# Two GroupNorm self-attention layers with residuals over four images

A Trainium2 kernel in raw Bass, and a series of changes to it. Each change is traced through the code, then its result is given.

Each of the eight units (two layers times B = 4 images, with HALF = 512, N = 1024 and TILES = 8) goes through GroupNorm, q/k/v projections, row maxima, exponentials, weighted values, a division by the denominators and a residual add into `slot(unit + B)` of `xs`. After a start-up for units 0 and 1, the tensor engine issues its matmuls in windows: window w runs `scores` and `values` of unit w, finishes unit w - 1, projects unit w + 2 and computes the score tiles for the row maxima of units w + 1 and w + 2. The scalar engine does the exponentials and most PSUM evacuation, vector does statistics, maxima and reciprocals, gpsimd sums the probability tiles and takes roots, and sync moves data. PSUM is full: two `ps_scores` buffers and `ps_max` of two banks each, and `ps_attn` and `ps_misc` of one bank each. Only counting semaphores order the five queues.

## The inputs

The reference program's inputs, by name, type and shape:

~~~text
x: float32 [4, 64, 32, 32]
L0_conv_norm_w: float32 [64]
L0_conv_norm_b: float32 [64]
L0_conv_Wq: float32 [64, 64]
L0_conv_bq: float32 [64]
L0_conv_Wk: float32 [64, 64]
L0_conv_bk: float32 [64]
L0_conv_Wv: float32 [64, 64]
L0_conv_bv: float32 [64]
L0_conv_Wo: float32 [64, 64]
L0_conv_bo: float32 [64]
L1_conv_gamma: float32 [64]
L1_conv_beta: float32 [64]
L1_conv_wq: float32 [64, 64]
L1_conv_bq: float32 [64]
L1_conv_wk: float32 [64, 64]
L1_conv_bk: float32 [64]
L1_conv_wv: float32 [64, 64]
L1_conv_bv: float32 [64]
L1_conv_wo: float32 [64, 64]
L1_conv_bo: float32 [64]
~~~

## The kernel

This version passes the check below.

~~~python
from contextlib import ExitStack
import concourse.bass as bass
from concourse import mybir
ALU = mybir.AluOpType
ACT = mybir.ActivationFunctionType
AX = mybir.AxisListType
F32 = mybir.dt.float32
F32R = mybir.dt.float32r
P = 128
C = P // 2
WA = WB = 0
WQ, WK = WA, WA + C
NORM_W, NORM_B, BIAS_QK = P, P + 1, P + 2
VAL_T = P + 3
OUT_W = VAL_T + P
BIAS_O, BIAS_V = OUT_W + P, OUT_W + P + 1
LAYER_COLS = OUT_W + P + 2
EPS = (1e-5, 1e-6)
LAYERS = 2
RING = 3
LEAD = 2
EARLY = 3
CHUNKS = 4
def attention_pair(nc, x, layer_params, consts, out):
    B, _, HALF = x.shape
    N = 2 * HALF
    TILES = N // P
    UNITS = LAYERS * B
    ADDS = TILES - 1
    SCALE = float(C) ** -0.5
    JS = HALF // P
    GN = 7
    STATS = 6
    IN_PLACE = list(range(32))
    PAIRED = [lane ^ 1 for lane in IN_PLACE]
    with ExitStack() as ctx:
        def sb(name, shape, dt=F32):
            return ctx.enter_context(nc.sbuf_tensor(name, shape, dt))
        def psum(name, shape):
            return ctx.enter_context(nc.psum_tensor(name, shape, F32))
        def sem(name):
            return ctx.enter_context(nc.semaphore(name))
        xs = sb("xs", [P, (LAYERS + 1) * B * HALF])
        layer = [sb(f"layer{n}", [P, LAYER_COLS]) for n in range(LAYERS)]
        wvo = [sb(f"wvo{n}", [P, P]) for n in range(LAYERS)]
        out_const = [sb(f"out_const{n}", [P, 1]) for n in range(LAYERS)]
        bias_q = [sb(f"bias_q{n}", [P, 1]) for n in range(LAYERS)]
        bias_k = [sb(f"bias_k{n}", [P, 1]) for n in range(LAYERS)]
        ident = sb("ident", [P, P])
        ones = sb("ones", [P, C])
        ones_r = sb("ones_r", [P, P], F32R)
        minus_half = sb("minus_half", [P, 1])
        stats = sb("stats", [P, 4 * STATS])
        group = sb("group", [P, 2])
        neg_mean = sb("neg_mean", [P, 1])
        var_eps = sb("var_eps", [P, 1])
        rstd = sb("rstd", [P, 1])
        gain = sb("gain", [P, 1])
        shift = sb("shift", [P, 1])
        h = sb("h", [P, HALF])
        q_hi = [sb(f"q_hi{b}", [P, HALF], F32R) for b in range(RING)]
        q_lo = [sb(f"q_lo{b}", [P, HALF], F32R) for b in range(RING)]
        keys = [sb(f"keys{b}", [P, 2 * N], F32R) for b in range(RING)]
        q_row = [sb(f"q_row{b}", [P, HALF], F32R) for b in range(2)]
        vals = [sb(f"vals{b}", [P, HALF]) for b in range(RING)]
        neg_part = [sb(f"neg_part{b}", [P, 2 * TILES]) for b in range(2)]
        neg_max = [sb(f"neg_max{b}", [P, TILES]) for b in range(2)]
        max_rows = sb("max_rows", [TILES, P], F32R)
        probs = [sb(f"probs{t}", [P, N]) for t in range(TILES)]
        prob_sum = [sb(f"prob_sum{b}", [P, N]) for b in range(2)]
        attn = [sb(f"attn{b}", [P, HALF]) for b in range(2)]
        den = sb("den", [P, HALF])
        rden = sb("rden", [P, HALF])
        ps_scores = [psum(f"ps_scores{b}", [P, N]) for b in range(2)]
        ps_max = psum("ps_max", [P, N])
        ps_attn = psum("ps_attn", [P, HALF])
        ps_misc = psum("ps_misc", [P, HALF])
        x_in = [sem(f"x_in{b}") for b in range(B)]
        params_in = [sem(f"params_in{n}") for n in range(LAYERS)]
        consts_in = sem("consts_in")
        ones_set = sem("ones_set")
        half_set = sem("half_set")
        ones_r_set = sem("ones_r_set")
        wvo_zero = sem("wvo_zero")
        rows_zero = sem("rows_zero")
        biases_set = sem("biases_set")
        setup_mm = sem("setup_mm")
        setup_done = sem("setup_done")
        gn_step = sem("gn_step")
        var_ready = sem("var_ready")
        rstd_ready = sem("rstd_ready")
        h_ready = sem("h_ready")
        proj_mm = sem("proj_mm")
        q_hi_done = sem("q_hi_done")
        k_hi_done = sem("k_hi_done")
        q_lo_done = sem("q_lo_done")
        k_lo_done = sem("k_lo_done")
        v_mm = sem("v_mm")
        v_copied = sem("v_copied")
        x_biased = sem("x_biased")
        full_done = sem("full_done")
        k_hi_swapped = [sem(f"k_hi_swapped{b}") for b in range(RING)]
        k_lo_swapped = [sem(f"k_lo_swapped{b}") for b in range(RING)]
        max_mm = sem("max_mm")
        max_done = sem("max_done")
        max_ready = sem("max_ready")
        max_turned = sem("max_turned")
        max_staged = sem("max_staged")
        row_in = [sem(f"row_in{b}") for b in range(2)]
        scores_mm = sem("scores_mm")
        exp_done = sem("exp_done")
        pv_mm = sem("pv_mm")
        added = sem("added")
        late_added = sem("late_added")
        den_mm = sem("den_mm")
        den_copied = sem("den_copied")
        attn_copied = sem("attn_copied")
        rden_done = sem("rden_done")
        normed = sem("normed")
        final_done = sem("final_done")
        last_normed = sem("last_normed")
        last_final = sem("last_final")
        stored = sem("stored")
        full_q, full_k = attn
        LAST = UNITS - 1
        LATE = prob_sum[(LAST + 1) % 2]
        def slot(unit):
            return slice(unit * HALF, (unit + 1) * HALF)
        def chunk(c):
            return slice(c * HALF // CHUNKS, (c + 1) * HALF // CHUNKS)
        def last_half(part):
            at = (LAST + B) * HALF + part * HALF // 2
            return slice(at, at + HALF // 2)
        def halves():
            return (slice(0, HALF), slice(HALF, N))
        def last_swap(unit):
            return 32 * (unit // RING + 1)
        def last_row(unit):
            return 16 * (unit // 2 + 1)
        block = ctx.enter_context(nc.Block())
        @block.sync
        def _(sp):
            for b in range(B):
                sp.dma_start(xs[:, slot(b)], x[b]).then_inc(x_in[b], 16)
            def swap_k_hi(u):
                t = keys[u % RING]
                sp.wait_ge(k_hi_done, u + 1)
                sp.dma_start(t[0:C, N:N + HALF].bitcast(F32), t[C:P, 0:HALF].bitcast(F32)).then_inc(k_hi_swapped[u % RING], 16)
                sp.dma_start(t[C:P, N:N + HALF].bitcast(F32), t[0:C, 0:HALF].bitcast(F32)).then_inc(k_hi_swapped[u % RING], 16)
            def swap_k_lo(u):
                t = keys[u % RING]
                sp.wait_ge(k_lo_done, u + 1)
                sp.dma_start(t[0:C, N + HALF:2 * N].bitcast(F32), t[C:P, HALF:N].bitcast(F32)).then_inc(k_lo_swapped[u % RING], 16)
                sp.dma_start(t[C:P, N + HALF:2 * N].bitcast(F32), t[0:C, HALF:N].bitcast(F32)).then_inc(k_lo_swapped[u % RING], 16)
            def place_rows(u):
                sp.wait_ge(max_staged, u + 1)
                if u < 2:
                    sp.wait_ge(rows_zero, u + 1)
                rows = q_row[u % 2][0:P:C, :].bitcast(F32).rearrange("p (t n) -> p t n", t=JS)
                sp.dma_start(rows, max_rows[:, :].bitcast(F32)).then_inc(row_in[u % 2], 16)
            def store(image):
                unit = UNITS - B + image
                sp.wait_ge(final_done, unit + 1)
                sp.dma_start(out[image], xs[:, slot(unit + B)]).then_inc(stored, 16)
            swap_k_hi(0)
            swap_k_lo(0)
            swap_k_hi(1)
            place_rows(0)
            swap_k_lo(1)
            for w in range(UNITS):
                if w + 2 < UNITS:
                    swap_k_hi(w + 2)
                    swap_k_lo(w + 2)
                if w + 1 < UNITS:
                    place_rows(w + 1)
                if w > B:
                    store(w - 1 - B)
            sp.wait_ge(last_final, 1)
            sp.dma_start(out[B - 1, :, 0:HALF // 2], xs[:, last_half(0)]).then_inc(stored, 16)
            sp.wait_ge(stored, 16 * (B + 1))
        @block.gpsimd
        def _(pool):
            pool.memset(ones[:, :], 1.0).then_inc(ones_set, 1)
            pool.memset(minus_half[:, :], -0.5).then_inc(half_set, 1)
            for n in range(LAYERS):
                pool.memset(wvo[n][:, :], 0.0).then_inc(wvo_zero, 1)
            pool.memset(ones_r[:, :].bitcast(F32), 1.0).then_inc(ones_r_set, 1)
            def root(u):
                pool.wait_ge(var_ready, u + 1)
                pool.tensor_tensor(rstd[:, :], var_eps[:, :], minus_half[:, :], ALU.pow).then_inc(rstd_ready, 1)
            def add(u, t):
                pool.wait_ge(exp_done, TILES * u + t + 1)
                if t == 1:
                    if u >= 2:
                        pool.wait_ge(den_mm, u - 1)
                    first = probs[0]
                else:
                    pool.wait_ge(added, ADDS * u + t - 1)
                    first = prob_sum[u % 2]
                pool.tensor_tensor(prob_sum[u % 2][:, :], first[:, :], probs[t][:, :], ALU.add).then_inc(added, 1)
            def finish(u):
                pool.wait_ge(rden_done, CHUNKS * (u + 1))
                pool.wait_ge(attn_copied, u + 1)
                a = attn[u % 2]
                pool.tensor_tensor(a[:, :], a[:, :], rden[:, :], ALU.mult).then_inc(normed, 1)
                pool.wait_ge(normed, u + 1)
                pool.wait_ge(x_biased, u + 1)
                pool.tensor_tensor(xs[:, slot(u + B)], a[:, :], xs[:, slot(u)], ALU.add).then_inc(final_done, 1)
            def lows(u):
                pool.wait_ge(q_hi_done, u + 1)
                pool.wait_ge(full_done, 2 * u + 1)
                pool.tensor_tensor(q_lo[u][:, :], full_q[:, :], q_hi[u][:, :].bitcast(F32),
                                   ALU.subtract).then_inc(q_lo_done, 1)
                pool.wait_ge(k_hi_done, u + 1)
                pool.wait_ge(full_done, 2 * u + 2)
                pool.tensor_tensor(keys[u][:, HALF:N], full_k[:, :], keys[u][:, 0:HALF].bitcast(F32),
                                   ALU.subtract).then_inc(k_lo_done, 1)
            pool.wait_ge(half_set, 1)
            root(0)
            for b in range(2):
                pool.memset(q_row[b][:, :].bitcast(F32), 0.0).then_inc(rows_zero, 1)
            root(1)
            lows(0)
            lows(1)
            root(2)
            for w in range(UNITS):
                for t in range(1, TILES if w < LAST else EARLY):
                    if t == 4 and 0 < w < LAST - 1:
                        finish(w - 1)
                    if t == TILES - 1 and w + 3 < UNITS:
                        root(w + 3)
                    add(w, t)
        @block.scalar
        def _(act):
            for n in range(LAYERS):
                act.dma_start(layer[n][:, :], layer_params[n]).then_inc(params_in[n], 16)
            act.dma_start(ident[:, :], consts[:, 0:P]).then_inc(consts_in, 16)
            def spread_biases(n):
                act.wait_ge(params_in[n], 16)
                for rows in (slice(0, C), slice(C, P)):
                    act.activation(bias_q[n][rows, :], layer[n][0:C, BIAS_QK:BIAS_QK + 1], ACT.Copy)
                    mm = act.activation(bias_k[n][rows, :], layer[n][C:P, BIAS_QK:BIAS_QK + 1], ACT.Copy)
                mm.then_inc(biases_set, 1)
            def apply_norm(u):
                act.wait_ge(gn_step, GN * u + 7)
                if u:
                    act.wait_ge(v_mm, u)
                act.activation(h[:, :], xs[:, slot(u)], ACT.Identity, bias=shift[:, :],
                               scale=gain[:, :]).then_inc(h_ready, 1)
            def high_q(u):
                act.wait_ge(biases_set, u // B + 1)
                act.wait_ge(proj_mm, u + 1)
                act.activation(q_hi[u % RING][:, 0:HALF], ps_scores[0][:, 0:HALF], ACT.Identity,
                               bias=bias_q[u // B][:, :]).then_inc(q_hi_done, 1)
            def high_k(u):
                act.activation(keys[u % RING][:, 0:HALF], ps_scores[0][:, HALF:N], ACT.Identity,
                               bias=bias_k[u // B][:, :]).then_inc(k_hi_done, 1)
            def copy_v(u):
                act.wait_ge(v_mm, u + 1)
                act.activation(vals[u % RING][:, :], ps_misc[:, :], ACT.Copy).then_inc(v_copied, 1)
            def bias_x(u):
                act.wait_ge(setup_done, u // B + 1)
                act.wait_ge(h_ready, u + 1)
                act.activation(xs[:, slot(u)], xs[:, slot(u)], ACT.Identity,
                               bias=out_const[u // B][:, :]).then_inc(x_biased, 1)
            def stage_max(u):
                if u:
                    act.wait_ge(row_in[(u - 1) % 2], last_row(u - 1))
                act.wait_ge(max_turned, u + 1)
                act.activation(max_rows[:, :], ps_misc[0:TILES, 0:P], ACT.Copy).then_inc(max_staged, 1)
            def exp(u, t):
                act.wait_ge(scores_mm, TILES * u + t + 1)
                if u:
                    act.wait_ge(pv_mm, TILES * (u - 1) + t + 1)
                    act.wait_ge(added, ADDS * (u - 1) + max(t, 1))
                act.activation(probs[t][:, :], ps_scores[t % 2][:, :], ACT.Exp, scale=SCALE).then_inc(exp_done, 1)
            def copy_den(u):
                act.wait_ge(den_mm, u + 1)
                if u:
                    act.wait_ge(rden_done, CHUNKS * u)
                act.activation(den[:, :], ps_misc[:, :], ACT.Copy).then_inc(den_copied, 1)
            def copy_attn(u):
                act.wait_ge(pv_mm, TILES * (u + 1))
                if u >= 2:
                    act.wait_ge(normed, u - 1)
                else:
                    act.wait_ge(k_lo_done, 2)
                act.activation(attn[u % 2][:, :], ps_attn[:, :], ACT.Copy).then_inc(attn_copied, 1)
            def full(u):
                act.wait_ge(q_hi_done, u + 1)
                if u:
                    act.wait_ge(q_lo_done, u)
                act.activation(full_q[:, :], ps_scores[0][:, 0:HALF], ACT.Identity,
                               bias=bias_q[u // B][:, :]).then_inc(full_done, 1)
                if u:
                    act.wait_ge(k_lo_done, u)
                act.activation(full_k[:, :], ps_scores[0][:, HALF:N], ACT.Identity,
                               bias=bias_k[u // B][:, :]).then_inc(full_done, 1)
            def setup(n):
                act.wait_ge(setup_mm, n + 1)
                act.wait_ge(wvo_zero, n + 1)
                for half in range(2):
                    rows = slice(half * C, half * C + C)
                    act.activation(wvo[n][rows, half * C:half * C + C], ps_attn[rows, 0:C], ACT.Copy)
                act.activation(out_const[n][:, :], ps_attn[:, C:C + 1], ACT.Identity,
                               bias=layer[n][:, BIAS_O:BIAS_O + 1]).then_inc(setup_done, 1)
            def affine(u):
                p = layer[u // B]
                act.wait_ge(rstd_ready, u + 1)
                act.activation(gain[:, :], rstd[:, :], ACT.Copy,
                               scale=p[:, NORM_W:NORM_W + 1]).then_inc(gn_step, 1)
                act.wait_ge(gn_step, GN * u + 6)
                act.activation(shift[:, :], neg_mean[:, :], ACT.Identity, scale=gain[:, :],
                               bias=p[:, NORM_B:NORM_B + 1]).then_inc(gn_step, 1)
            spread_biases(0)
            setup(0)
            apply_norm(0)
            act.wait_ge(proj_mm, 1)
            high_k(0)
            full(0)
            affine(1)
            apply_norm(1)
            copy_v(0)
            high_q(1)
            high_k(1)
            full(1)
            copy_v(1)
            bias_x(0)
            bias_x(1)
            spread_biases(1)
            stage_max(0)
            setup(1)
            for w in range(UNITS):
                prep = w + 2 < UNITS
                exp(w, 0)
                exp(w, 1)
                if w:
                    copy_attn(w - 1)
                    copy_den(w - 1)
                if prep:
                    apply_norm(w + 2)
                exp(w, 2)
                exp(w, 3)
                if prep:
                    high_q(w + 2)
                    high_k(w + 2)
                    copy_v(w + 2)
                exp(w, 4)
                exp(w, 5)
                if prep:
                    bias_x(w + 2)
                if w + 1 < UNITS:
                    stage_max(w + 1)
                exp(w, 6)
                exp(w, 7)
            copy_attn(LAST)
            act.wait_ge(last_final, 2)
            act.dma_start(out[B - 1, :, HALF // 2:HALF], xs[:, last_half(1)]).then_inc(stored, 16)
        @block.vector
        def _(dve):
            def gn_group(u):
                base = GN * u
                if u:
                    dve.wait_ge(gn_step, base)
                    dve.wait_ge(rstd_ready, u)
                dve.bn_stats(stats[:, 0:STATS], xs[:, slot(u)]).then_inc(gn_step, 1)
                dve.wait_ge(gn_step, base + 1)
                dve.stream_shuffle(stats[:, STATS:2 * STATS], stats[:, 0:STATS], PAIRED).then_inc(gn_step, 1)
                dve.wait_ge(gn_step, base + 2)
                dve.stream_shuffle(stats[0:C, 2 * STATS:4 * STATS], stats[C:P, 0:2 * STATS], IN_PLACE)
                dve.stream_shuffle(stats[C:P, 2 * STATS:4 * STATS], stats[0:C, 0:2 * STATS], IN_PLACE).then_inc(gn_step, 1)
                dve.wait_ge(gn_step, base + 3)
                dve.bn_aggr(group[:, :], stats[:, :]).then_inc(gn_step, 1)
                dve.wait_ge(gn_step, base + 4)
                dve.tensor_scalar(var_eps[:, :], group[:, 1:2], EPS[u // B], None, ALU.add).then_inc(var_ready, 1)
                dve.tensor_scalar(neg_mean[:, :], group[:, 0:1], -1.0, None, ALU.mult).then_inc(gn_step, 1)
            def gn_affine(u):
                base = GN * u
                p = layer[u // B]
                dve.wait_ge(rstd_ready, u + 1)
                if u:
                    dve.wait_ge(h_ready, u)
                dve.tensor_scalar(gain[:, :], rstd[:, :], p[:, NORM_W:NORM_W + 1], None, ALU.mult).then_inc(gn_step, 1)
                dve.wait_ge(gn_step, base + 6)
                dve.tensor_scalar(shift[:, :], neg_mean[:, :], gain[:, :], p[:, NORM_B:NORM_B + 1],
                                  ALU.mult, ALU.add).then_inc(gn_step, 1)
            def low_q(u):
                dve.wait_ge(q_hi_done, u + 1)
                dve.scalar_tensor_tensor(out=q_lo[u % RING][:, :], in0=ps_scores[0][:, 0:HALF],
                                         scalar=bias_q[u // B][:, :],
                                         in1=q_hi[u % RING][:, 0:HALF].bitcast(F32),
                                         op0=ALU.add, op1=ALU.subtract).then_inc(q_lo_done, 1)
            def low_k(u):
                dve.wait_ge(k_hi_done, u + 1)
                dve.scalar_tensor_tensor(out=keys[u % RING][:, HALF:N], in0=ps_scores[0][:, HALF:N],
                                         scalar=bias_k[u // B][:, :],
                                         in1=keys[u % RING][:, 0:HALF].bitcast(F32),
                                         op0=ALU.add, op1=ALU.subtract).then_inc(k_lo_done, 1)
            def row_max(u, t, ps=ps_max):
                block_, j = divmod(t, JS)
                at = block_ * TILES + j
                dve.wait_ge(max_mm, TILES * u + t + 1)
                dve.tensor_reduce(neg_part[u % 2][:, at:at + JS + 1:JS],
                                  ps[:, :].rearrange("p (h n) -> p h n", h=2), AX.X, ALU.max,
                                  negate=True).then_inc(max_done, 1)
                if t == TILES - 1:
                    dve.wait_ge(max_done, TILES * (u + 1))
                    if u >= 2:
                        dve.wait_ge(max_turned, u - 1)
                    dve.tensor_reduce(neg_max[u % 2][:, :],
                                      neg_part[u % 2][:, :].rearrange("p (b t) -> p t b", b=2), AX.X,
                                      ALU.min).then_inc(max_ready, 1)
            def reciprocal(u, c):
                if c == 0:
                    dve.wait_ge(den_copied, u + 1)
                    if u:
                        dve.wait_ge(normed, u)
                dve.reciprocal(rden[:, chunk(c)], den[:, chunk(c)]).then_inc(rden_done, 1)
            def finish(u):
                a = attn[u % 2]
                dve.wait_ge(attn_copied, u + 1)
                dve.wait_ge(rden_done, CHUNKS * (u + 1))
                dve.tensor_tensor(a[:, :], a[:, :], rden[:, :], ALU.mult).then_inc(normed, 1)
                dve.wait_ge(normed, u + 1)
                dve.wait_ge(x_biased, u + 1)
                dve.tensor_tensor(xs[:, slot(u + B)], a[:, :], xs[:, slot(u)], ALU.add).then_inc(final_done, 1)
            def add_late(t):
                dve.wait_ge(exp_done, TILES * LAST + t + 1)
                if t == EARLY + 1:
                    dve.wait_ge(den_mm, LAST)
                    first = probs[EARLY]
                else:
                    dve.wait_ge(late_added, t - EARLY - 1)
                    first = LATE
                dve.tensor_tensor(LATE[:, :], first[:, :], probs[t][:, :], ALU.add).then_inc(late_added, 1)
            dve.wait_ge(x_in[0], 16)
            gn_group(0)
            dve.wait_ge(params_in[0], 16)
            gn_affine(0)
            dve.wait_ge(x_in[1], 16)
            gn_group(1)
            dve.wait_ge(biases_set, 1)
            dve.wait_ge(proj_mm, 1)
            dve.tensor_scalar(q_hi[0][:, :], ps_scores[0][:, 0:HALF], bias_q[0][:, :], None,
                              ALU.add).then_inc(q_hi_done, 1)
            for t in range(TILES):
                row_max(0, t, (ps_max, ps_scores[1])[t % 2])
            row_max(1, 0, ps_max)
            row_max(1, 1, ps_scores[1])
            dve.wait_ge(x_in[2], 16)
            gn_group(2)
            for b in range(3, B):
                dve.wait_ge(x_in[b], 16)
            for w in range(UNITS):
                prep = w + 2 < UNITS
                nxt = w + 1 < UNITS
                if nxt:
                    row_max(w + 1, 2)
                if prep and not w:
                    gn_affine(w + 2)
                if nxt:
                    row_max(w + 1, 3)
                if prep and w:
                    gn_affine(w + 2)
                if nxt:
                    row_max(w + 1, 4)
                if w and prep:
                    reciprocal(w - 1, 0)
                if nxt:
                    row_max(w + 1, 5)
                if w and not prep:
                    reciprocal(w - 1, 0)
                if w:
                    reciprocal(w - 1, 1)
                if prep:
                    low_q(w + 2)
                    low_k(w + 2)
                elif nxt:
                    row_max(w + 1, 6)
                if w:
                    reciprocal(w - 1, 2)
                    reciprocal(w - 1, 3)
                if prep:
                    row_max(w + 1, 6)
                if nxt:
                    row_max(w + 1, 7)
                if w >= LAST - 1:
                    finish(w - 1)
                if prep:
                    row_max(w + 2, 0)
                    row_max(w + 2, 1)
                if w + 3 < UNITS:
                    if w + 3 >= B:
                        dve.wait_ge(final_done, w + 3 - B + 1)
                    gn_group(w + 3)
                if w == LAST:
                    for t in range(EARLY + 1, TILES - 1):
                        add_late(t)
            a = attn[LAST % 2]
            dve.wait_ge(normed, LAST)
            dve.wait_ge(den_mm, UNITS)
            for c in range(CHUNKS):
                dve.reciprocal(rden[:, chunk(c)], ps_misc[:, chunk(c)]).then_inc(rden_done, 1)
            dve.wait_ge(attn_copied, UNITS)
            dve.wait_ge(x_biased, UNITS)
            dve.wait_ge(rden_done, CHUNKS * UNITS)
            for part in range(2):
                cols = slice(part * HALF // 2, (part + 1) * HALF // 2)
                dve.tensor_tensor(a[:, cols], a[:, cols], rden[:, cols], ALU.mult).then_inc(last_normed, 1)
                dve.wait_ge(last_normed, part + 1)
                dve.tensor_tensor(xs[:, last_half(part)], a[:, cols],
                                  xs[:, LAST * HALF + cols.start:LAST * HALF + cols.stop],
                                  ALU.add).then_inc(last_final, 1)
        @block.tensor
        def _(pe):
            def keep_warm(times, ps=ps_scores[1]):
                for _ in range(times):
                    pe.matmul(ps[0:C, 0:C], ones[:, :], ones[:, :], start=True, stop=True)
            def project(u):
                p = layer[u // B]
                pe.wait_ge(h_ready, u + 1)
                first, second = slice(0, C), slice(C, P)
                q, k = ps_scores[0][:, 0:HALF], ps_scores[0][:, HALF:N]
                pe.matmul(q[first, :], p[first, WQ:WQ + C], h[first, :], start=True, stop=True)
                pe.matmul(q[second, :], p[second, WQ:WQ + C], h[second, :], start=True, stop=True)
                pe.matmul(k[second, :], p[first, WK:WK + C], h[first, :], start=True, stop=True)
                pe.matmul(k[first, :], p[second, WK:WK + C], h[second, :], start=True, stop=True).then_inc(proj_mm, 1)
            def project_v(u):
                for j in range(JS):
                    cols = slice(j * P, (j + 1) * P)
                    mm = pe.matmul(ps_misc[:, cols], h[:, cols], wvo[u // B][:, :], start=True, stop=True)
                mm.then_inc(v_mm, 1)
            def max_scores(u, t, ps=ps_max):
                block_, j = divmod(t, JS)
                q, k = q_hi[u % RING], keys[u % RING]
                if t == 0:
                    pe.wait_ge(q_hi_done, u + 1)
                    pe.wait_ge(k_hi_done, u + 1)
                elif t == JS:
                    pe.wait_ge(k_hi_swapped[u % RING], last_swap(u))
                mine, cols = slice(j * P, (j + 1) * P), slice(block_ * N, block_ * N + HALF)
                pe.matmul(ps[:, 0:HALF], q[0:C, mine], k[0:C, cols], start=True, stop=True)
                pe.matmul(ps[:, HALF:N], q[C:P, mine], k[C:P, cols], start=True, stop=True).then_inc(max_mm, 1)
            def turn_max(u):
                pe.wait_ge(max_ready, u + 1)
                pe.transpose(ps_misc[0:TILES, 0:P], neg_max[u % 2][:, :], ident[:, :]).then_inc(max_turned, 1)
            def scores(u, t):
                q, ql, k, row = q_hi[u % RING], q_lo[u % RING], keys[u % RING], q_row[u % 2]
                if t == 0:
                    pe.wait_ge(k_lo_swapped[u % RING], last_swap(u))
                    pe.wait_ge(q_lo_done, u + 1)
                g = TILES * u + t
                if g >= 2:
                    pe.wait_ge(exp_done, g - 1)
                ps = ps_scores[t % 2]
                n, j = divmod(t, JS)
                a, b = (1 - n) * N + j * P, n * N + j * P
                top, low = slice(0, C), slice(C, P)
                left, right = ps[:, 0:HALF], ps[:, HALF:N]
                pe.matmul(left, k[top, a:a + P], q[top, 0:HALF], start=True, stop=False)
                pe.matmul(right, k[low, b:b + P], q[low, 0:HALF], start=True, stop=False)
                pe.matmul(left, k[top, a:a + P], ql[top, :], start=False, stop=False)
                pe.matmul(right, k[low, b:b + P], ql[low, :], start=False, stop=False)
                pe.matmul(left, k[top, a + HALF:a + HALF + P], q[top, 0:HALF], start=False, stop=False)
                pe.matmul(right, k[low, b + HALF:b + HALF + P], q[low, 0:HALF], start=False, stop=False)
                if t == 0:
                    pe.wait_ge(row_in[u % 2], last_row(u))
                pe.matmul(left, ones_r[top, :], row[top, :], start=False, stop=True)
                pe.matmul(right, ones_r[low, :], row[low, :], start=False, stop=True).then_inc(scores_mm, 1)
            def values(u, t):
                if t == 0:
                    pe.wait_ge(v_copied, u + 1)
                    if u:
                        pe.wait_ge(attn_copied, u)
                pe.wait_ge(exp_done, TILES * u + t + 1)
                n, j = divmod(t, JS)
                v = vals[u % RING][:, j * P + n * C:j * P + n * C + C]
                for half, cols in enumerate(halves()):
                    mm = pe.matmul(ps_attn[half * C:(half + 1) * C, :], v, probs[t][:, cols],
                                   start=(t == 0), stop=(t == TILES - 1))
                mm.then_inc(pv_mm, 1)
            def denominators(u):
                pe.wait_ge(added, ADDS * (u + 1))
                for half, cols in enumerate(halves()):
                    mm = pe.matmul(ps_misc[half * C:(half + 1) * C, :], ones[:, :], prob_sum[u % 2][:, cols],
                                   start=True, stop=True)
                mm.then_inc(den_mm, 1)
            def denominators_last(part):
                if part == 0:
                    pe.wait_ge(den_copied, LAST)
                    pe.wait_ge(added, ADDS * LAST + EARLY - 1)
                elif part == 1:
                    pe.wait_ge(exp_done, TILES * UNITS)
                else:
                    pe.wait_ge(late_added, TILES - EARLY - 2)
                summed = (prob_sum[LAST % 2], probs[TILES - 1], LATE)[part]
                for half, cols in enumerate(halves()):
                    mm = pe.matmul(ps_misc[half * C:(half + 1) * C, :], ones[:, :], summed[:, cols],
                                   start=(part == 0), stop=(part == 2))
                if part == 2:
                    mm.then_inc(den_mm, 1)
            def setup(n):
                p = layer[n]
                pe.wait_ge(params_in[n], 16)
                if n:
                    pe.wait_ge(setup_done, n)
                pe.matmul(ps_attn[:, 0:C], p[0:C, VAL_T:VAL_T + P], p[0:C, OUT_W:OUT_W + C], start=True, stop=True)
                pe.matmul(ps_attn[:, C:C + 1], p[0:C, OUT_W:OUT_W + P], p[0:C, BIAS_V:BIAS_V + 1],
                          start=True, stop=True).then_inc(setup_mm, 1)
            pe.wait_ge(ones_set, 1)
            keep_warm(20)
            setup(0)
            keep_warm(12)
            project(0)
            keep_warm(5)
            max_scores(0, 0, ps_max)
            max_scores(0, 1, ps_scores[1])
            pe.wait_ge(setup_done, 1)
            project_v(0)
            pe.wait_ge(max_done, 1)
            max_scores(0, 2, ps_max)
            keep_warm(4, ps_attn)
            pe.wait_ge(full_done, 2)
            project(1)
            pe.wait_ge(max_done, 2)
            max_scores(0, 3, ps_scores[1])
            pe.wait_ge(max_done, 3)
            max_scores(0, 4, ps_max)
            pe.wait_ge(v_copied, 1)
            project_v(1)
            for t in range(5, TILES):
                pe.wait_ge(max_done, t - 1)
                max_scores(0, t, (ps_max, ps_scores[1])[t % 2])
                keep_warm(6, ps_attn)
            pe.wait_ge(max_done, TILES - 1)
            max_scores(1, 0, ps_max)
            setup(1)
            pe.wait_ge(consts_in, 16)
            pe.wait_ge(v_copied, 2)
            turn_max(0)
            pe.wait_ge(max_done, TILES)
            max_scores(1, 1, ps_scores[1])
            pe.wait_ge(setup_done, 2)
            keep_warm(12, ps_attn)
            pe.wait_ge(ones_r_set, 1)
            pe.wait_ge(full_done, 4)
            for w in range(UNITS):
                prep = w + 2 < UNITS
                nxt = w + 1 < UNITS
                def next_max(m):
                    if m < TILES and nxt:
                        pe.wait_ge(max_done, TILES * (w + 1) + m)
                        max_scores(w + 1, m)
                    elif m >= TILES and prep:
                        pe.wait_ge(max_done, TILES * (w + 2) + m - TILES)
                        max_scores(w + 2, m - TILES)
                if w:
                    next_max(2)
                scores(w, 0)
                if w == 0:
                    next_max(2)
                scores(w, 1)
                next_max(3)
                if w:
                    values(w - 1, 6)
                    values(w - 1, 7)
                    if prep:
                        pe.wait_ge(max_staged, w + 1)
                        denominators(w - 1)
                next_max(4)
                scores(w, 2)
                scores(w, 3)
                if w and not prep:
                    pe.wait_ge(max_staged, min(w + 1, UNITS))
                    denominators(w - 1)
                next_max(5)
                if prep:
                    pe.wait_ge(exp_done, TILES * w + 3)
                    project(w + 2)
                    if w:
                        pe.wait_ge(den_copied, w)
                    else:
                        pe.wait_ge(max_staged, 1)
                    project_v(w + 2)
                values(w, 0)
                values(w, 1)
                next_max(6)
                if prep:
                    pe.wait_ge(q_lo_done, w + 3)
                    pe.wait_ge(k_lo_done, w + 3)
                scores(w, 4)
                scores(w, 5)
                next_max(7)
                values(w, 2)
                values(w, 3)
                if nxt:
                    if prep:
                        pe.wait_ge(v_copied, w + 3)
                    elif w:
                        pe.wait_ge(den_copied, w)
                    turn_max(w + 1)
                next_max(8)
                scores(w, 6)
                scores(w, 7)
                next_max(9)
                if w < LAST:
                    values(w, 4)
                    values(w, 5)
            denominators_last(0)
            values(LAST, 4)
            denominators_last(1)
            denominators_last(2)
            values(LAST, 5)
            values(LAST, 6)
            values(LAST, 7)
def pack_layer(np, wq, wk, bq, bk, v_rows, o_cols, bv, bo, norm_w, norm_b):
    C = wq.shape[0]
    p = np.zeros((P, LAYER_COLS), wq.dtype)
    for half, at in enumerate((WA, WB)):
        rows = slice(half * C, half * C + C)
        p[rows, at:at + C] = wq
        p[rows, at + C:at + P] = wk
        p[rows, NORM_W] = norm_w
        p[rows, NORM_B] = norm_b
        p[rows, BIAS_QK] = (bq, bk)[half]
        p[rows, BIAS_O] = bo
        p[0:C, VAL_T + half * C:VAL_T + half * C + C] = v_rows
        p[0:C, OUT_W + half * C:OUT_W + half * C + C] = o_cols
    p[0:C, BIAS_V] = bv
    return p
def kernel(**inputs):
    import numpy as np
    import concourse.bacc as bacc
    from concourse.bass_utils import run_bass_kernel_spmd
    a = {k: np.asarray(v) for k, v in inputs.items()}
    x = a["x"]
    B, C, H, W = x.shape
    half = H * W // 2
    xh = np.ascontiguousarray(x.reshape(B, C, 2, half).transpose(0, 2, 1, 3).reshape(B, 2 * C, half))
    g0 = lambda n: a["L0_conv_" + n]
    g1 = lambda n: a["L1_conv_" + n]
    layers = np.stack([
        pack_layer(np, g0("Wq"), g0("Wk"), g0("bq"), g0("bk"), g0("Wv").T, g0("Wo"), g0("bv"), g0("bo"),
                   g0("norm_w"), g0("norm_b")),
        pack_layer(np, g1("wq").T, g1("wk").T, g1("bq"), g1("bk"), g1("wv"), g1("wo").T, g1("bv"), g1("bo"),
                   g1("gamma"), g1("beta")),
    ])
    per_group = C // 32
    group = np.arange(P) % C // per_group
    consts = np.concatenate([np.eye(P), (group[:, None] == group[None, :]) / (4 * per_group)], 1).astype(np.float32)
    nc = bacc.Bacc("TRN2", target_bir_lowering=False, num_devices=1)
    arrays = {"x_dram": xh, "layers_dram": layers, "consts_dram": consts}
    aps = [nc.dram_tensor(k, v.shape, F32, kind="ExternalInput").ap() for k, v in arrays.items()]
    out = nc.dram_tensor("out_dram", xh.shape, F32, kind="ExternalOutput").ap()
    attention_pair(nc, *aps, out)
    r = run_bass_kernel_spmd(nc, [arrays], core_ids=[0])
    got = r.results[0]["out_dram"]
    return got.reshape(B, 2, C, half).transpose(0, 2, 1, 3).reshape(B, C, H, W)
~~~

## The check

Each version is built for the chip and then run in the instruction-level simulator with its race detector on. The run must end, and the outputs must be finite and agree with the reference within bounds. A version can fail by a data race (a PSUM bank conflict among them), a semaphore race, a deadlock, NaN or inf, wrong values, a read of memory that it has not written, or a refusal by the build. The simulator fills memory that was never written with NaN and refuses most reads of bytes that still belong to an earlier tile.

## Change 1, to the kernel above

~~~diff
--- before.py
+++ after.py
@@ -140,7 +140,8 @@
         block = ctx.enter_context(nc.Block())
         @block.sync
         def _(sp):
-            for b in range(B):
+            sp.dma_start(xs[0:C, slot(0)], x[0, 0:C]).then_inc(x_in[0], 16)
+            for b in range(1, B):
                 sp.dma_start(xs[:, slot(b)], x[b]).then_inc(x_in[b], 16)
             def swap_k_hi(u):
                 t = keys[u % RING]
@@ -222,16 +223,16 @@
             root(1)
             lows(0)
             lows(1)
-            root(2)
             for w in range(UNITS):
+                if w + 2 < UNITS:
+                    root(w + 2)
                 for t in range(1, TILES if w < LAST else EARLY):
                     if t == 4 and 0 < w < LAST - 1:
                         finish(w - 1)
-                    if t == TILES - 1 and w + 3 < UNITS:
-                        root(w + 3)
                     add(w, t)
         @block.scalar
         def _(act):
+            act.dma_start(xs[C:P, slot(0)], x[0, C:P]).then_inc(x_in[0], 16)
             for n in range(LAYERS):
                 act.dma_start(layer[n][:, :], layer_params[n]).then_inc(params_in[n], 16)
             act.dma_start(ident[:, :], consts[:, 0:P]).then_inc(consts_in, 16)
@@ -433,7 +434,7 @@
                     dve.wait_ge(late_added, t - EARLY - 1)
                     first = LATE
                 dve.tensor_tensor(LATE[:, :], first[:, :], probs[t][:, :], ALU.add).then_inc(late_added, 1)
-            dve.wait_ge(x_in[0], 16)
+            dve.wait_ge(x_in[0], 32)
             gn_group(0)
             dve.wait_ge(params_in[0], 16)
             gn_affine(0)
@@ -456,7 +457,7 @@
                 nxt = w + 1 < UNITS
                 if nxt:
                     row_max(w + 1, 2)
-                if prep and not w:
+                if prep:
                     gn_affine(w + 2)
                 if nxt:
                     row_max(w + 1, 3)
~~~

The change splits the load of `x[0]` between the sync and scalar queues, moves `root(w + 2)` to the start of each gpsimd window, and relaxes the first `gn_affine(w + 2)` condition to `prep`. Two things are to be checked: whether `root(w + 2)` always finds `var_ready` reachable without a circular wait, and whether each unit adds exactly `GN` increments to `gn_step`.

`root(w + 2)` waits for `var_ready` at w + 3, raised by `gn_group(w + 2)`. The vector engine issues that before its loop for w = 0 and at the end of window w - 1 otherwise. It asks gpsimd for `rstd_ready` at w + 2 and, from unit 4 on, `final_done` at w - 1. Both come from gpsimd work ahead of `root(w + 2)`, so no circle forms.

`gn_group` adds 5 to `gn_step` and `gn_affine` adds 2. The later `if prep and w:` with its own `gn_affine(w + 2)` is still there, so in window 1 `gn_affine(3)` runs twice. The first call brings `gn_step` to 28, and its `shift` instruction reads `gain`. `row_max(2, 3)` follows. The second call waits for `rstd_ready` at 4 and `h_ready` at 3, both already met, and writes `gain`. Nothing ahead of it on the vector queue waits for 28, so this write is unordered against that read.

The rewritten number is the same. The second fault does harm: `gn_step` then stands at 30, so the wait for 29 behind `bn_stats` in `gn_group(4)` is met early. That comes later in the window.

Verdict: it fails with a data race.

Result: the version failed with a data race.

~~~text
RaceCondition: Single-core race (core 0)
WRITE(gain) without proper synchronization with prior op READ(gain) which is DVE instruction #58, but this WRITE is only synchronized with DVE instructions through #57.
Prior Instruction I-909 : DVE TensorScalarPtr wait:S[gn_step]>=27 out=[dt.float32@shift_set:[[1, 128], [1, 1]]] in=[dt.float32@neg_mean_set:[[1, 128], [1, 1]], dt.float32@gain_set:[[1, 128], [1, 1]], dt.float32@layer0_set+129:[[389, 128], [1, 1]]] op0=AluOpType.mult reverse0=False op1=AluOpType.add reverse1=False apply_transpose=False is_tensor_scalar_addr=False is_scalar_tensor_tensor=False is_tensor_tensor_scan=False negate_second_output=False  update:S[gn_step]++1
[cut]
~~~

## Change 2, to the kernel above

~~~diff
--- before.py
+++ after.py
@@ -73,8 +73,8 @@
         rden = sb("rden", [P, HALF])
         ps_scores = [psum(f"ps_scores{b}", [P, N]) for b in range(2)]
         ps_max = psum("ps_max", [P, N])
-        ps_attn = psum("ps_attn", [P, HALF])
-        ps_misc = psum("ps_misc", [P, HALF])
+        ps_pair = psum("ps_pair", [P, N])
+        ps_attn, ps_misc = ps_pair[:, 0:HALF], ps_pair[:, HALF:N]
         x_in = [sem(f"x_in{b}") for b in range(B)]
         params_in = [sem(f"params_in{n}") for n in range(LAYERS)]
         consts_in = sem("consts_in")
@@ -257,7 +257,9 @@
                                bias=bias_k[u // B][:, :]).then_inc(k_hi_done, 1)
             def copy_v(u):
                 act.wait_ge(v_mm, u + 1)
-                act.activation(vals[u % RING][:, :], ps_misc[:, :], ACT.Copy).then_inc(v_copied, 1)
+                ps = (ps_scores[1] if u >= 2 else ps_pair)[:, :].rearrange("p (h n) -> p h n", h=2)
+                act.activation(vals[u % RING][:, :].rearrange("p (h n) -> p h n", h=2), ps[:, :, 0:JS * C],
+                               ACT.Copy).then_inc(v_copied, 1)
             def bias_x(u):
                 act.wait_ge(setup_done, u // B + 1)
                 act.wait_ge(h_ready, u + 1)
@@ -526,9 +528,11 @@
                 pe.matmul(k[second, :], p[first, WK:WK + C], h[first, :], start=True, stop=True)
                 pe.matmul(k[first, :], p[second, WK:WK + C], h[second, :], start=True, stop=True).then_inc(proj_mm, 1)
             def project_v(u):
+                ps, v = ps_scores[1] if u >= 2 else ps_pair, wvo[u // B]
                 for j in range(JS):
-                    cols = slice(j * P, (j + 1) * P)
-                    mm = pe.matmul(ps_misc[:, cols], h[:, cols], wvo[u // B][:, :], start=True, stop=True)
+                    cols, at = slice(j * P, (j + 1) * P), j * C
+                    pe.matmul(ps[:, at:at + C], h[0:C, cols], v[0:C, 0:C], start=True, stop=True)
+                    mm = pe.matmul(ps[:, HALF + at:HALF + at + C], h[C:P, cols], v[C:P, C:P], start=True, stop=True)
                 mm.then_inc(v_mm, 1)
             def max_scores(u, t, ps=ps_max):
                 block_, j = divmod(t, JS)
@@ -574,7 +578,7 @@
                         pe.wait_ge(attn_copied, u)
                 pe.wait_ge(exp_done, TILES * u + t + 1)
                 n, j = divmod(t, JS)
-                v = vals[u % RING][:, j * P + n * C:j * P + n * C + C]
+                v = vals[u % RING][:, n * JS * C + j * C:n * JS * C + (j + 1) * C]
                 for half, cols in enumerate(halves()):
                     mm = pe.matmul(ps_attn[half * C:(half + 1) * C, :], v, probs[t][:, cols],
                                    start=(t == 0), stop=(t == TILES - 1))
@@ -619,7 +623,7 @@
             project_v(0)
             pe.wait_ge(max_done, 1)
             max_scores(0, 2, ps_max)
-            keep_warm(4, ps_attn)
+            keep_warm(4, ps_attn[:, HALF - C:HALF])
             pe.wait_ge(full_done, 2)
             project(1)
             pe.wait_ge(max_done, 2)
@@ -631,12 +635,12 @@
             for t in range(5, TILES):
                 pe.wait_ge(max_done, t - 1)
                 max_scores(0, t, (ps_max, ps_scores[1])[t % 2])
-                keep_warm(6, ps_attn)
+                keep_warm(6, ps_attn[:, HALF - C:HALF])
             pe.wait_ge(max_done, TILES - 1)
             max_scores(1, 0, ps_max)
+            pe.wait_ge(v_copied, 2)
             setup(1)
             pe.wait_ge(consts_in, 16)
-            pe.wait_ge(v_copied, 2)
             turn_max(0)
             pe.wait_ge(max_done, TILES)
             max_scores(1, 1, ps_scores[1])
@@ -677,10 +681,7 @@
                 if prep:
                     pe.wait_ge(exp_done, TILES * w + 3)
                     project(w + 2)
-                    if w:
-                        pe.wait_ge(den_copied, w)
-                    else:
-                        pe.wait_ge(max_staged, 1)
+                    pe.wait_ge(exp_done, TILES * w + 4)
                     project_v(w + 2)
                 values(w, 0)
                 values(w, 1)
@@ -689,15 +690,17 @@
                     pe.wait_ge(q_lo_done, w + 3)
                     pe.wait_ge(k_lo_done, w + 3)
                 scores(w, 4)
+                if prep:
+                    pe.wait_ge(v_copied, w + 3)
                 scores(w, 5)
                 next_max(7)
                 values(w, 2)
                 values(w, 3)
                 if nxt:
-                    if prep:
-                        pe.wait_ge(v_copied, w + 3)
-                    elif w:
+                    if w:
                         pe.wait_ge(den_copied, w)
+                    else:
+                        pe.wait_ge(max_staged, 1)
                     turn_max(w + 1)
                 next_max(8)
                 scores(w, 6)
~~~

The change joins `ps_attn` and `ps_misc` into `ps_pair`, computes the values per half into `ps_pair` or `ps_scores[1]`, regroups `vals`, and moves several waits. Two things are to be checked: whether `keep_warm` on the tail of `ps_attn` stays clear of `copy_v` reading `ps_pair`, and whether `ps_scores[1]` is free between `exp(w, 3)` and `scores(w, 5)` for `project_v` and `copy_v`.

`project_v(0)` writes columns 0-255 and 512-767 of `ps_pair` and raises `v_mm` to 1. The tensor engine then waits for `max_done` at 1, issues `max_scores(0, 2, ps_max)` and goes on to `keep_warm(4, ps_attn[:, HALF - C:HALF])`. Those matmuls write partitions 0-63, columns 448-511. `copy_v(0)` waits only for `v_mm` at 1 and reads columns 0-255 and 512-767 on all partitions.

The bytes are disjoint, but a bank holds 512 fp32 columns, so 0-255 and 448-511 lie in one. `pe.wait_ge(v_copied, 1)` stands further down, ahead of `project_v(1)`, and no scalar wait ahead of `copy_v(0)` covers the warming matmuls. Write and read can therefore meet in one bank and the same quadrants. The Trainium skill, "PSUM — Partial Sum Buffer", says that the hardware does not arbitrate and that colliding reads mostly get wrong data. `keep_warm(6, ...)` repeats the fault later against `copy_v(1)`.

For `ps_scores[1]`, `exp_done` at `TILES * w + 4` precedes `project_v(w + 2)`, and `v_copied` at w + 3 precedes `scores(w, 5)`. That place holds, but start-up has already broken.

Verdict: it fails with a data race.

Result: the version failed with a data race.

~~~text
PsumBankConflict: PSUM bank conflict (core 0): Activation READ(ps_pair) and the earlier PE WRITE(ps_pair) both use PSUM bank 6, partitions 0-31, and nothing orders them: the earlier instruction is PE instruction #61 and engine Activation is only synchronized with PE instructions through #55. Two engines may not access one 2048-byte PSUM bank within the same 32-partition quadrant at the same time, reads included and whether or not their bytes overlap (here partitions 0-63 on PE and 0-127 on Activation): the bank is one single-ported RAM per partition and the hardware does not arbitrate. On trn2 the NEFF runs to completion and NRT reports TRAINIUM_NC_ERROR_TYPE_PSUM_COLLISION (NRT_EXEC_COMPLETED_WITH_ERR, code 1004), a colliding read can return corrupted data and a colliding Activation or DVE write is mostly dropped; measured for every pairing of a PE write, an Activation read or write and a DVE read or write in one block, clean across quadrants and across banks. Order the two with a semaphore wait, or put them on different banks. (neuron-cc's scheduler fences such pairs, in a pass concourse does not run; Tile serializes the accesses to each PSUM bank.)
[cut]
~~~

## Change 3, to the kernel above

~~~diff
--- before.py
+++ after.py
@@ -140,7 +140,8 @@
         block = ctx.enter_context(nc.Block())
         @block.sync
         def _(sp):
-            for b in range(B):
+            sp.dma_start(xs[0:C, slot(0)], x[0, 0:C]).then_inc(x_in[0], 16)
+            for b in range(1, B):
                 sp.dma_start(xs[:, slot(b)], x[b]).then_inc(x_in[b], 16)
             def swap_k_hi(u):
                 t = keys[u % RING]
@@ -222,16 +223,16 @@
             root(1)
             lows(0)
             lows(1)
-            root(2)
             for w in range(UNITS):
+                if w + 2 < UNITS:
+                    root(w + 2)
                 for t in range(1, TILES if w < LAST else EARLY):
                     if t == 4 and 0 < w < LAST - 1:
                         finish(w - 1)
-                    if t == TILES - 1 and w + 3 < UNITS:
-                        root(w + 3)
                     add(w, t)
         @block.scalar
         def _(act):
+            act.dma_start(xs[C:P, slot(0)], x[0, C:P]).then_inc(x_in[0], 16)
             for n in range(LAYERS):
                 act.dma_start(layer[n][:, :], layer_params[n]).then_inc(params_in[n], 16)
             act.dma_start(ident[:, :], consts[:, 0:P]).then_inc(consts_in, 16)
@@ -433,7 +434,7 @@
                     dve.wait_ge(late_added, t - EARLY - 1)
                     first = LATE
                 dve.tensor_tensor(LATE[:, :], first[:, :], probs[t][:, :], ALU.add).then_inc(late_added, 1)
-            dve.wait_ge(x_in[0], 16)
+            dve.wait_ge(x_in[0], 32)
             gn_group(0)
             dve.wait_ge(params_in[0], 16)
             gn_affine(0)
@@ -456,12 +457,10 @@
                 nxt = w + 1 < UNITS
                 if nxt:
                     row_max(w + 1, 2)
-                if prep and not w:
+                if prep:
                     gn_affine(w + 2)
                 if nxt:
                     row_max(w + 1, 3)
-                if prep and w:
-                    gn_affine(w + 2)
                 if nxt:
                     row_max(w + 1, 4)
                 if w and prep:
~~~

The change splits the load of `x[0]` over two queues, moves `root(w + 2)` to the start of each gpsimd window, and places every `gn_affine(w + 2)` after `row_max(w + 1, 2)`. Two things are to be checked: whether `gn_affine`, `root` and `gn_group` wait on one another without a cycle, and whether `x_in[0]` at 32 means that both halves of `slot(0)` have landed.

`gn_affine(w + 2)` waits for `rstd_ready` at w + 3 and `h_ready` at w + 2. The second is `apply_norm(w + 1)`, issued before scalar window w. The first is `root(w + 2)`, which opens gpsimd window w and waits for `gn_group(w + 2)`, issued before vector window w. That group needs `gn_step` at 7(w + 2), from the preceding unit's affine, and from unit 4 on `final_done` at w - 1, from `finish(w - 2)` in gpsimd window w - 1. Gpsimd leaves window w - 1 after `exp(w - 1, 7)`; the maxima that the tensor engine awaits ahead of `scores(w - 1, 7)` go up to `row_max(w, 7)`, in vector window w - 1. Each wait points backwards, and each unit adds 5 + 2 = 7, so there is no cycle.

The sync DMA writes partitions 0-63 of `slot(0)`, the scalar DMA 64-127, each adding 16 to `x_in[0]`. No other DMA uses that semaphore, so 32 needs every increment of both. `bn_stats` follows the wait, and the later readers follow `gn_step`, so both halves have landed.

Verdict: it passes the check.

Result: the version passed the check.

## Change 4, to the kernel above

~~~diff
--- before.py
+++ after.py
@@ -257,7 +257,14 @@
                                bias=bias_k[u // B][:, :]).then_inc(k_hi_done, 1)
             def copy_v(u):
                 act.wait_ge(v_mm, u + 1)
-                act.activation(vals[u % RING][:, :], ps_misc[:, :], ACT.Copy).then_inc(v_copied, 1)
+                v = vals[u % RING][:, :]
+                if u < 2:
+                    act.activation(v.rearrange("p (n j c) -> p j n c", n=2, j=JS),
+                                   ps_misc[:, :].rearrange("p (j n c) -> p j n c", j=JS, n=2), ACT.Copy).then_inc(v_copied, 1)
+                else:
+                    act.activation(v.rearrange("p (n m) -> p n m", n=2),
+                                   ps_scores[1][:, :].rearrange("p (n m) -> p n m", n=2)[:, :, 0:JS * C],
+                                   ACT.Copy).then_inc(v_copied, 1)
             def bias_x(u):
                 act.wait_ge(setup_done, u // B + 1)
                 act.wait_ge(h_ready, u + 1)
@@ -526,9 +533,14 @@
                 pe.matmul(k[second, :], p[first, WK:WK + C], h[first, :], start=True, stop=True)
                 pe.matmul(k[first, :], p[second, WK:WK + C], h[second, :], start=True, stop=True).then_inc(proj_mm, 1)
             def project_v(u):
+                ps, v = ps_scores[1], wvo[u // B]
                 for j in range(JS):
-                    cols = slice(j * P, (j + 1) * P)
-                    mm = pe.matmul(ps_misc[:, cols], h[:, cols], wvo[u // B][:, :], start=True, stop=True)
+                    cols, at = slice(j * P, (j + 1) * P), j * C
+                    if u < 2:
+                        mm = pe.matmul(ps_misc[:, cols], h[:, cols], v[:, :], start=True, stop=True)
+                    else:
+                        pe.matmul(ps[:, at:at + C], h[0:C, cols], v[0:C, 0:C], start=True, stop=True)
+                        mm = pe.matmul(ps[:, HALF + at:HALF + at + C], h[C:P, cols], v[C:P, C:P], start=True, stop=True)
                 mm.then_inc(v_mm, 1)
             def max_scores(u, t, ps=ps_max):
                 block_, j = divmod(t, JS)
@@ -574,7 +586,7 @@
                         pe.wait_ge(attn_copied, u)
                 pe.wait_ge(exp_done, TILES * u + t + 1)
                 n, j = divmod(t, JS)
-                v = vals[u % RING][:, j * P + n * C:j * P + n * C + C]
+                v = vals[u % RING][:, n * JS * C + j * C:n * JS * C + (j + 1) * C]
                 for half, cols in enumerate(halves()):
                     mm = pe.matmul(ps_attn[half * C:(half + 1) * C, :], v, probs[t][:, cols],
                                    start=(t == 0), stop=(t == TILES - 1))
@@ -634,9 +646,9 @@
                 keep_warm(6, ps_attn)
             pe.wait_ge(max_done, TILES - 1)
             max_scores(1, 0, ps_max)
+            pe.wait_ge(v_copied, 2)
             setup(1)
             pe.wait_ge(consts_in, 16)
-            pe.wait_ge(v_copied, 2)
             turn_max(0)
             pe.wait_ge(max_done, TILES)
             max_scores(1, 1, ps_scores[1])
@@ -677,10 +689,7 @@
                 if prep:
                     pe.wait_ge(exp_done, TILES * w + 3)
                     project(w + 2)
-                    if w:
-                        pe.wait_ge(den_copied, w)
-                    else:
-                        pe.wait_ge(max_staged, 1)
+                    pe.wait_ge(exp_done, TILES * w + 4)
                     project_v(w + 2)
                 values(w, 0)
                 values(w, 1)
@@ -689,15 +698,17 @@
                     pe.wait_ge(q_lo_done, w + 3)
                     pe.wait_ge(k_lo_done, w + 3)
                 scores(w, 4)
+                if prep:
+                    pe.wait_ge(v_copied, w + 3)
                 scores(w, 5)
                 next_max(7)
                 values(w, 2)
                 values(w, 3)
                 if nxt:
-                    if prep:
-                        pe.wait_ge(v_copied, w + 3)
-                    elif w:
+                    if w:
                         pe.wait_ge(den_copied, w)
+                    else:
+                        pe.wait_ge(max_staged, 1)
                     turn_max(w + 1)
                 next_max(8)
                 scores(w, 6)
~~~

The change sends the values of units from 2 on through `ps_scores[1]`, regroups `vals` by half, and adjusts the waits around them. Two things are to be checked: whether the columns that `copy_v` writes in both branches match the slice `values` reads, and whether the waits on `exp_done` and `v_copied` keep `project_v` and `copy_v` apart from `scores` and `exp` on `ps_scores[1]`.

For units 0 and 1, `project_v` leaves half n of block j at column j * 128 + n * 64 of `ps_misc`, and `copy_v` moves it to n * 256 + j * 64 of `vals`. From unit 2 on, the half sits at n * 512 + j * 64 of `ps_scores[1]`; copying the first 256 columns of each half puts it at n * 256 + j * 64 too. `values` reads `n * JS * C + j * C`, which is n * 256 + j * 64. `wvo` is zero off its two diagonal blocks, so the per-half matmuls give the same numbers, and the columns match.

`exp(w, 3)` is the last reader of `ps_scores[1]` before `project_v(w + 2)`, which waits for `exp_done` at `TILES * w + 4`. `copy_v(w + 2)` waits for `v_mm` at w + 3. `scores(w, 4)` uses `ps_scores[0]`, and `scores(w, 5)`, the next writer, waits for `v_copied` at w + 3. `exp(w, 5)` waits for `scores_mm`. `copy_v(w + 2)` precedes `exp(w, 4)` on the scalar queue and needs nothing from `scores(w, 5)`, so the buffer changes hands in order. On `ps_misc`, `turn_max(w + 1)` now waits for `den_copied` at w, or for `max_staged` at 1 in window 0, which covers its last scalar reader.

Verdict: it passes the check.

Result: the version passed the check.

## Change 5, to the kernel above

~~~diff
--- before.py
+++ after.py
@@ -232,6 +232,7 @@
                     add(w, t)
         @block.scalar
         def _(act):
+            act.dma_start(xs[C:P, slot(0)], x[0, C:P]).then_inc(x_in[0], 16)
             for n in range(LAYERS):
                 act.dma_start(layer[n][:, :], layer_params[n]).then_inc(params_in[n], 16)
             act.dma_start(ident[:, :], consts[:, 0:P]).then_inc(consts_in, 16)
~~~

The change adds a scalar-queue DMA of `x[0, C:P]` into `xs[C:P, slot(0)]` that also increments `x_in[0]`. Two things are to be checked: whether the wait for `x_in[0]` at 16 implies that all of `slot(0)` has landed, and whether the two DMAs that write `xs[C:P, slot(0)]` are ordered against each other and against its readers.

Sync's first DMA writes all 128 partitions of `slot(0)` and adds 16 to `x_in[0]`. The new scalar DMA adds 16 more, for 32 in all, while vector still has `dve.wait_ge(x_in[0], 16)`. Two DMAs in flight on one semaphore fill each other's count. The scalar DMA alone can supply 16 with partitions 0-63 still on their way, so the wait no longer covers the slot.

Both DMAs write partitions 64-127, columns 0-511 of `xs`. The sync one is first on its queue and the scalar one first on its own, and the scalar one waits for nothing. Two DMAs on different queues are ordered only by a waited semaphore, and none stands between them, so this is an unordered pair of writes to `xs`.

The pair is met first, because both DMAs are issued before `bn_stats` reads. Both carry the same bytes of `x[0, C:P]`, so the double write alone would not change a chip's data; the early wait, the second fault, lets `bn_stats` read rows that have not landed.

Verdict: it fails with a data race.

Result: the version failed with a data race.

~~~text
RaceCondition: Single-core race (core 0)
WRITE(xs) without proper synchronization with prior op WRITE(xs) that updates x_in0 to 16, but this WRITE only waited on x_in0 >= 0. Both are SDMA packets (numbered per (queue, engine) ring, over the whole run, in the order their producers registered them): prior is packets on HWDGE queue of SP (qSPDynamicHW) engines 0,1,2,3,4,5,6,7,8,9,10,11,12,13,14,15 (#0 on engine 0); current is packets on HWDGE queue of Activation (qActDynamicHW) engines 0,1,2,3,4,5,6,7,8,9,10,11,12,13,14,15 (#0 on engine 0): different DMA queues, and nothing but a waited semaphore orders packets across queues. Remedy: wa [cut]
[cut]
~~~

## Change 6, on top of change 4

~~~diff
--- before.py
+++ after.py
@@ -643,7 +643,7 @@
             for t in range(5, TILES):
                 pe.wait_ge(max_done, t - 1)
                 max_scores(0, t, (ps_max, ps_scores[1])[t % 2])
-                keep_warm(6, ps_attn)
+                keep_warm(6, ps_attn[:, HALF - C:HALF])
             pe.wait_ge(max_done, TILES - 1)
             max_scores(1, 0, ps_max)
             pe.wait_ge(v_copied, 2)
~~~

The change points the `keep_warm(6, ...)` calls in the start-up loop at the last `C` columns of `ps_attn` instead of its first. Two things are to be checked: whether slicing that access pattern again inside `keep_warm` stays within `ps_attn`, and whether no result or open accumulation in the bank of `ps_attn` is still needed when those matmuls run.

`ps_attn` has 512 columns. `ps_attn[:, HALF - C:HALF]` is columns 448-511, and `keep_warm` takes `ps[0:C, 0:C]` of it: partitions 0-63 and exactly those 64 columns. The second slice counts from the start of the first, as `q[first, :]` does in `project`, so every write stays inside `ps_attn`.

The loop issues three calls of six matmuls, each with `start=True, stop=True`. The results of `setup(0)`, columns 0-64 of `ps_attn`, are copied out by the scalar `setup(0)`. The tensor engine waited for that with `pe.wait_ge(setup_done, 1)` ahead of `project_v(0)`. `setup(1)` comes after the loop and starts afresh, and `values(0, 0)` opens the first accumulation in that bank later still with `start=(t == 0)`. No group is open.

Scalar reads of `ps_attn` resume only with `setup(1)`, which waits for `setup_mm` at 2, raised behind these matmuls. `copy_v(1)` runs meanwhile, but for `u < 2` it reads `ps_misc`, a bank of its own. Nothing needed is overwritten and no two engines share the bank.

Verdict: it passes the check.

Result: the version passed the check.

## Change 7, on top of change 4

~~~diff
--- before.py
+++ after.py
@@ -586,7 +586,7 @@
                         pe.wait_ge(attn_copied, u)
                 pe.wait_ge(exp_done, TILES * u + t + 1)
                 n, j = divmod(t, JS)
-                v = vals[u % RING][:, n * JS * C + j * C:n * JS * C + (j + 1) * C]
+                v = vals[u % RING][:, j * P + n * C:j * P + n * C + C]
                 for half, cols in enumerate(halves()):
                     mm = pe.matmul(ps_attn[half * C:(half + 1) * C, :], v, probs[t][:, cols],
                                    start=(t == 0), stop=(t == TILES - 1))
~~~

The change makes `values` take its stationary slice of `vals` at `j * P + n * C` instead of `n * JS * C + j * C`. Two things are to be checked: whether the wait for `v_copied` at `u + 1` covers every column the slice reads, and whether the slice names the columns where `copy_v` put half `n` of block `j`.

`copy_v` fills all 512 columns of `vals[u % RING]` with one activation in either branch and raises `v_copied` once per unit. `values(u, 0)` waits for `v_copied` at u + 1, and the later tiles of the unit follow on the same queue. Every column that the slice can name is written, so this place holds.

Both branches of `copy_v` store half n of block j at n * 256 + j * 64. `values` now reads at j * 128 + n * 64. The two agree for (n, j) = (0, 0), column 0, and (1, 3), column 448. For the other six tiles they differ: (0, 1) reads column 128, half 0 of block 2; (0, 2) reads 256, half 1 of block 0; (1, 0) reads 64, half 0 of block 1.

The probabilities of those key tiles are multiplied by the values of other keys. Each of the eight column blocks is still used once, and the denominators do not read `vals`. The result stays finite and well ordered, but the attention sums pair weights with the wrong values in every unit, so the outputs are wrong.

Verdict: it gives wrong values.

Result: the version gave wrong values.

~~~text
output 0 (4, 64, 32, 32): relative error 2.752e-01 (under 2e-2 is asked for); farthest at (0, 35, 4, 15): 0.05470442771911621 for -3.5589866638183594
~~~
